# A change to a kernel

A Trainium2 kernel in raw Bass. Each change is traced through the code before it is run; then its result is given, and at the end why.

## The inputs

From the reference program:

~~~python
kernel_name = 'mk_macaron_d1_jaxref_r2_2e8390'
~~~

The reference program's inputs, by name, type and shape:

~~~text
L0_attn_x: float32 [8, 2048, 512]
L0_attn_x_proj_w: float32 [96, 512]
L0_attn_x_proj_b: float32 [96]
L0_attn_dt_proj_w: float32 [512, 64]
L0_attn_dt_proj_b: float32 [512]
L0_attn_A_log: float32 [512, 16]
L0_ffn_W_r: float32 [512, 512]
L0_ffn_W_k: float32 [512, 512]
L0_ffn_W_v: float32 [512, 512]
L0_ffn_mu_r: float32 [512]
L0_ffn_mu_k: float32 [512]
~~~

## The kernel

This version passes the check below.

~~~python
from contextlib import ExitStack
import concourse.bass as bass
from concourse import mybir
F32 = mybir.dt.float32
ALU = mybir.AluOpType
ACT = mybir.ActivationFunctionType
P = 128
T = 512
TT = T // P
D = 512
DG = D // P
N = 16
RANK = 64
PROJ = RANK + 2 * N
EPS = 1e-5
RING = 4
BG = 4
PER_BATCH = 4
WEIGHTS_LOADED = 16 * 11
PHASES = 4 * N
def some(piece, lag, *ks):
    return [(piece, k, lag) for k in ks]
ORDER = [
    some("V2", 3, 3) + some("K1", 0, 0),
    some("K1", 0, 1, 2),
    some("K1", 0, 3) + some("R1", 0, 0),
    some("R1", 0, 1, 2),
    some("R1", 0, 3) + some("V1", 0, 0),
    some("V1", 0, 1) + some("T2", 2, 0, 1) + some("V1", 0, 2),
    some("T2", 2, 2, 3) + some("V1", 0, 3),
    some("K2", 2, 0),
    some("K2", 2, 1, 2),
    some("K2", 2, 3) + some("Z", 0, 0, 1),
    some("Z", 0, 2, 3) + some("R2", 2, 0),
    some("P", 0, 0) + some("R2", 2, 1),
    some("C", 0, 0) + some("D", 0, 0, 1) + some("R2", 2, 2),
    some("D", 0, 2, 3) + some("R2", 2, 3),
    some("T1", -1, 0, 1) + some("V2", 2, 0) + some("T1", -1, 2),
    some("T1", -1, 3) + some("V2", 2, 1, 2),
]
PE_STEPS = {"T": 1, "Z": 1, "K": DG, "R": DG, "V": DG, "P": DG, "C": 1, "D": 1}
ACT_STEPS = {"T": 2, "Z": 1, "K": 2, "R": 1, "V": 0, "P": 2, "C": 1, "D": 2}
STATS_SLOT = 10
KIND = {"1": 0, "2": 1, "Z": 2}
LAGS = range(-1, 4)
def timetable():
    pe, act, dve = ([[] for _ in range(PHASES)] for _ in range(3))
    pool = [[] for _ in range(N)]
    filled_at, read_at = {}, {}
    for slot, pieces in enumerate(ORDER):
        steps = [(lag, p, k, s) for p, k, lag in pieces for s in range(PE_STEPS[p[0]])]
        for r, (lag, p, k, s) in enumerate(steps):
            phase = 4 * slot + r * 4 // len(steps)
            pe[phase].append((lag, p, k, s))
            filled_at[p, k] = lag * PHASES + phase
    in_turn = sorted(filled_at, key=lambda piece: filled_at[piece] % PHASES)
    def place(table, at, *what):
        while len(table[at % PHASES]) >= 2:
            at += 1
        table[at % PHASES].append((at // PHASES,) + what)
        return at
    def give_pool(at, what, k):
        slot = at // 4 + 1
        pool[slot % N].append((slot // N, what, k, 0))
        return 4 * slot - 1
    for p, k in in_turn:
        at = filled_at[p, k]
        for s in range(ACT_STEPS[p[0]]):
            at = place(act, at + (p[0] == "K" and s == 1), p, k, s)
        read_at[p, k] = at
    for g in range(DG):
        read_at["E", g] = place(act, read_at["D", g] + 1, "E", g, 0)
    at = max(read_at["E", g] for g in range(DG)) + 1
    act[at % PHASES].insert(0, (at // PHASES, "L", 0, 0))
    give_pool(at, "dt", 0)
    for p, k in in_turn:
        if p[0] == "T":
            for s in range(2):
                read_at[p, k] = place(dve, read_at[p, k], p, k, s)
        if p[0] == "V":
            at = place(dve, max(filled_at[p, k], read_at["R" + p[1], k]), p, k, 0)
            read_at[p, k] = give_pool(at, "A" + p[1], k)
    for kind, at in (("2", 2 * PHASES + 4), ("Z", read_at["V1", TT - 1] + 1), ("1", -PHASES + 4 * STATS_SLOT)):
        for s in range(TT + 1):
            at = place(dve, at, "S" + kind, 0, s)
        give_pool(at, "N" + kind, 0)
    return pe, act, dve, pool
class Step:
    def __init__(self, i, turn, chunks):
        self.i, self.turn, self.chunks = i, turn, chunks
    def has(self, lag):
        return 0 <= self.i - lag < self.chunks
    def due(self, entries):
        return [(p, k, s, self.i - lag) for lag, p, k, s in entries if self.has(lag)]
def bank_table(chunks):
    table = {}
    for i in range(-1, chunks + 3):
        for piece, k, lag in (p for pieces in ORDER for p in pieces):
            if 0 <= i - lag < chunks:
                table[i - lag, piece, k] = len(table)
    return table
def macaron_kernel(nc, x, ident, wr_t, wk_t, wv_t, mu_r, mu_k, xp_t, xp_b, dt_t, dt_b, a_log, scratch, out):
    chunks = x.shape[0]
    fills = bank_table(chunks)
    pe_share, act_share, dve_share, pool_share = timetable()
    fills_per_chunk = sum(len(p) for p in ORDER)
    assert chunks % PER_BATCH == 0 and chunks >= 8 and (PER_BATCH * fills_per_chunk) % RING == 0
    with ExitStack() as ctx:
        def sb(name, shape):
            return ctx.enter_context(nc.sbuf_tensor(name, shape, F32))
        def ps(name, shape):
            return ctx.enter_context(nc.psum_tensor(name, shape, F32))
        rates = {}
        def sem(name, per_chunk=0):
            s = ctx.enter_context(nc.semaphore(name))
            rates[name] = (s, per_chunk)
            return name
        eye = sb("eye", [P, P])
        w_r = sb("w_r", [P, DG, D])
        w_k = sb("w_k", [P, DG, D])
        w_v = sb("w_v", [P, DG, D])
        w_x = sb("w_x", [P, DG, PROJ])
        w_dt = sb("w_dt", [RANK + 1, D])
        b_x = sb("b_x", [PROJ, 1])
        mu = sb("mu", [P, 2, DG])
        one_mu = sb("one_mu", [P, 2, DG])
        neg_a = sb("neg_a", [P, DG, N])
        zero = sb("zero", [P, DG])
        minus_half = sb("minus_half", [P, TT])
        xs = sb("xs", [P, RING, TT, D])
        xn = sb("xn", [P, TT, D])
        mixed = sb("mixed", [P, 2, 2, DG, T + 1])
        key = sb("key", [P, DG, T])
        gate = sb("gate", [P, TT, D])
        gated = sb("gated", [P, 2, D])
        z_t = sb("z_t", [P, DG, T])
        dt_r = sb("dt_r", [RANK + 1, T])
        bc_t = sb("bc_t", [2 * N, T])
        bc_tok = sb("bc_tok", [P, 2, TT, 2 * N])
        dt = sb("dt", [P, 2, DG, T])
        u = sb("u", [P, DG, T])
        relu_z = mixed[:, 1, 1, :, 0:T]
        b_all = sb("b_all", [P, 2, BG, T])
        dbx = sb("dbx", [P, 2, DG, T])
        h = sb("h", [P, 2, DG, T])
        state = sb("state", [P, N, DG])
        stats = sb("stats", [P, 3, TT, 6])
        mean_var = sb("mean_var", [P, 3, TT, 2])
        neg_mean = sb("neg_mean", [P, 3, TT])
        rstd = sb("rstd", [P, 3, TT])
        ring = ps("ring", [P, RING, 512])
        dec = ps("dec", [P, 2, 512])
        h_tok = ps("h_tok", [P, 2, 512])
        weights_in = sem("weights_in")
        consts = sem("consts")
        a_exp = sem("a_exp")
        x_in = [sem(f"x_in{b}", 4) for b in range(RING)]
        stored = sem("stored", 16)
        scratch_in = sem("scratch_in", 16)
        b_in = [sem(f"b_in{b}", 32) for b in range(2)]
        filled = sem("filled", fills_per_chunk)
        done = [sem(f"done{b}", fills_per_chunk / RING) for b in range(RING)]
        bn_done = [sem(f"bn_done{k}", TT) for k in range(3)]
        stats_ready = [sem(f"stats_ready{k}", TT) for k in range(3)]
        small = [sem(f"small{k}", 3) for k in range(3)]
        normed = [sem(f"normed{k}", TT) for k in range(3)]
        turned = sem("turned", 2 * DG)
        carried = sem("carried", 2)
        squared = sem("squared", 2 * DG)
        x_added = sem("x_added", 2 * TT)
        exp_done = sem("exp_done", DG)
        log_done = sem("log_done", DG)
        dt_ready = sem("dt_ready", DG)
        u_ready = sem("u_ready", DG)
        dbx_ready = sem("dbx_ready", N)
        saved = sem("saved", N)
        dec_ready = sem("dec_ready", N * DG)
        scanned = sem("scanned", N * DG)
        h_turned = sem("h_turned", N * TT)
        summed = sem("summed", N * TT)
        def S(name):
            return rates[name][0]
        def wait(eng, it, name, value):
            s, per_chunk = rates[name]
            if it.turn is not None:
                eng.wait_ge(s, it.turn * int(PER_BATCH * per_chunk) + value)
            elif value > 0:
                eng.wait_ge(s, value)
        def ffn_number(kind, j):
            if kind == 0:
                return j if j <= 2 else 2 * j - 2
            return min(2 * j + 3, chunks + j)
        def bank(j, piece, k):
            return fills[j, piece, k] % RING
        def wait_filled(eng, it, j, piece, k):
            wait(eng, it, filled, fills[j, piece, k] + 1)
        def wait_done(eng, it, j, piece, k):
            f = fills[j, piece, k]
            wait(eng, it, done[f % RING], f // RING + 1)
        def transposed_before(it, slot):
            last = 0
            for i in (it.i - 1, it.i):
                for pieces in ORDER[:slot if i == it.i else N]:
                    for piece, k, lag in pieces:
                        if piece[0] in "TZ" and (i - lag, piece, k) in fills:
                            last = fills[i - lag, piece, k] + 1
            return last
        def program(eng, body):
            for i in range(-1, 3):
                body(Step(i, None, chunks))
            with eng.Fori(0, (chunks - PER_BATCH) // PER_BATCH) as turn:
                for i in range(3, 3 + PER_BATCH):
                    body(Step(i, turn, chunks))
            for i in range(chunks - 1, chunks + 3):
                body(Step(i, None, chunks))
        block = ctx.enter_context(nc.Block())
        @block.sync
        def _(sp):
            for dst, src in ((eye[:], ident), (mu[:, 0], mu_r), (mu[:, 1], mu_k), (b_x[:], xp_b),
                             (neg_a[:], a_log), (w_k[:], wk_t), (w_r[:], wr_t), (w_v[:], wv_t), (w_x[:], xp_t),
                             (w_dt[0:RANK, :], dt_t), (w_dt[RANK:RANK + 1, :], dt_b)):
                sp.dma_start(dst, src).then_inc(S(weights_in), 16)
            def load_b(it, j, group):
                half = group % 2
                wait(sp, it, dbx_ready, N * j + BG * (group - 1))
                rows = scratch[j % 2, BG * group:BG * (group + 1), :].unsqueeze(0).broadcast_to([P, BG, T])
                sp.dma_start(b_all[:, half], rows).then_inc(S(b_in[half]), 16)
            def dram_chunk(tensor, it, j):
                chunk = tensor[j] if it.turn is None else tensor[it.turn * PER_BATCH + j]
                return chunk.rearrange("(t p) d -> p t d", p=P)
            def body(it):
                if it.has(3):
                    j = it.i - 3
                    wait(sp, it, x_added, TT * (ffn_number(1, j) + 1))
                    sp.dma_start(dram_chunk(out, it, j), xs[:, j % RING]).then_inc(S(stored), 16)
                    wait(sp, it, stored, 16 * (j + 1))
                if it.has(-1):
                    j = it.i + 1
                    sp.dma_start(xs[:, j % RING], dram_chunk(x, it, j)).then_inc(S(x_in[j % RING]), 16)
                if it.has(1):
                    load_b(it, it.i - 1, 2)
                    load_b(it, it.i - 1, 3)
                if it.has(0):
                    j = it.i
                    wait_done(sp, it, j, "P", 0)
                    wait(sp, it, b_in[1], 32 * (j - 1))
                    sp.dma_start(scratch[j % 2], bc_t[0:N, :]).then_inc(S(scratch_in), 16)
                    wait(sp, it, scratch_in, 16 * (j + 1))
                    load_b(it, j, 0)
                    load_b(it, j, 1)
            program(sp, body)
            sp.wait_ge(S(stored), 16 * chunks)
        @block.gpsimd
        def _(pool):
            pool.memset(zero[:], 0.0)
            pool.memset(minus_half[:], -0.5)
            pool.memset(mixed[:, :, :, :, T:T + 1], 0.0)
            pool.wait_ge(S(weights_in), WEIGHTS_LOADED)
            pool.tensor_scalar(one_mu[:], mu[:], -1.0, 1.0, ALU.mult, ALU.add)
            pool.tensor_scalar(w_v[:], w_v[:], 0.25, None, ALU.mult)
            pool.wait_ge(S(a_exp), 1)
            pool.tensor_scalar(neg_a[:], neg_a[:], -1.0, None, ALU.mult).then_inc(S(consts), 1)
            def normalize(it, j, kind, slot):
                wait(pool, it, stats_ready[kind], TT * (j + 1))
                pool.tensor_scalar(neg_mean[:, kind], mean_var[:, kind, :, 0], -1.0, None, ALU.mult).then_inc(
                    S(small[kind]), 1)
                pool.tensor_scalar(rstd[:, kind], mean_var[:, kind, :, 1], EPS, None, ALU.add).then_inc(
                    S(small[kind]), 1)
                wait(pool, it, small[kind], 3 * j + 2)
                pool.tensor_tensor(rstd[:, kind], rstd[:, kind], minus_half[:], ALU.pow).then_inc(S(small[kind]), 1)
                wait(pool, it, small[kind], 3 * j + 3)
                wait(pool, it, filled, transposed_before(it, slot))
                for t in range(TT):
                    pool.tensor_scalar(xn[:, t], xs[:, j % RING, t], neg_mean[:, kind, t:t + 1],
                                       rstd[:, kind, t:t + 1], ALU.add, ALU.mult).then_inc(S(normed[kind]), 1)
            def add(it, j, which, t):
                wait_done(pool, it, j, "V" + which, t)
                pool.tensor_tensor(xs[:, j % RING, t], xs[:, j % RING, t], gated[:, t % 2], ALU.add).then_inc(
                    S(x_added), 1)
            def step_sizes(it, j):
                for g in range(DG):
                    wait(pool, it, log_done, DG * j + g + 1)
                    pool.tensor_tensor(dt[:, j % 2, g], dt[:, j % 2, g], relu_z[:, g], ALU.add).then_inc(
                        S(dt_ready), 1)
            def driving_terms(it, j):
                wait(pool, it, dbx_ready, N * j)
                for g in range(DG):
                    wait(pool, it, dt_ready, DG * j + g + 1)
                    pool.tensor_tensor(u[:, g], dt[:, j % 2, g], z_t[:, g], ALU.mult).then_inc(S(u_ready), 1)
            def save_state(j, n):
                pool.tensor_copy(state[:, n, :], h[:, n % 2, :, T - 1]).then_inc(S(saved), 1)
            def drive(it, j, n):
                wait(pool, it, scanned, DG * (N * j + n - 1))
                if n >= 2:
                    save_state(j, n - 2)
                elif j > 0:
                    save_state(j - 1, n - 2 + N)
                if n == 0:
                    wait(pool, it, u_ready, DG * (j + 1))
                if n % BG == 0:
                    group = n // BG
                    wait(pool, it, b_in[group % 2], 32 * j + 16 * (group // 2 + 1))
                b_n = b_all[:, (n // BG) % 2, n % BG].unsqueeze(1).broadcast_to([P, DG, T])
                pool.tensor_tensor(dbx[:, n % 2], u[:], b_n, ALU.mult).then_inc(S(dbx_ready), 1)
            def body(it):
                for slot in range(N):
                    for what, k, _, j in it.due(pool_share[slot]):
                        if what[0] == "A":
                            add(it, j, what[1], k)
                        if what[0] == "N":
                            normalize(it, j, KIND[what[1]], slot)
                        if what == "dt":
                            step_sizes(it, j)
                    if it.has(1):
                        drive(it, it.i - 1, slot)
                if it.has(0):
                    driving_terms(it, it.i)
            program(pool, body)
        @block.scalar
        def _(act):
            act.wait_ge(S(weights_in), WEIGHTS_LOADED)
            act.activation(neg_a[:], neg_a[:], ACT.Exp).then_inc(S(a_exp), 1)
            act.wait_ge(S(consts), 2)
            def decay(it, j, n, g):
                unit = n * DG + g
                if n == 0:
                    wait(act, it, dt_ready, DG * j + g + 1)
                wait(act, it, scanned, N * DG * j + unit - 1)
                act.activation(dec[:, unit % 2], dt[:, j % 2, g], ACT.Exp,
                               scale=neg_a[:, g, n:n + 1]).then_inc(S(dec_ready), 1)
            def first_x_prev(it, j, kind):
                q = ffn_number(kind, j)
                if j > 0:
                    wait(act, it, turned, DG * (ffn_number(kind, j - 1) + 1))
                for rk in range(2):
                    ins = act.copy(mixed[:, kind, rk, :, 0],
                                   zero[:] if j % PER_BATCH == 0 else mixed[:, kind, rk, :, T])
                ins.then_inc(S(carried), 1)
                wait(act, it, carried, q + 1)
            def read_bank(it, j, piece, k, step):
                b = bank(j, piece, k)
                src, free, what = ring[:, b], S(done[b]), piece[0]
                if step == 0:
                    if what == "T" and k == 0:
                        first_x_prev(it, j, KIND[piece[1]])
                    if what == "Z" and k == 0:
                        wait(act, it, u_ready, DG * j)
                    if what == "P":
                        wait(act, it, scratch_in, 16 * j)
                    if what == "C":
                        wait(act, it, summed, N * TT * (j - 1))
                    wait_filled(act, it, j, piece, k)
                if what == "T":
                    ins = act.activation(mixed[:, KIND[piece[1]], step, k, 1:T + 1], src, ACT.Copy,
                                         scale=one_mu[:, step, k:k + 1])
                    if step == 1:
                        ins.then_inc(S(turned), 1)
                elif what == "K" and step == 0:
                    act.activation(key[:, k], src, ACT.Relu).then_inc(free, 1)
                elif what == "K":
                    wait_done(act, it, j, piece, k)
                    act.activation(key[:, k], key[:, k], ACT.Square).then_inc(S(squared), 1)
                elif what == "R":
                    act.activation(gate[:, k], src, ACT.Tanh, scale=0.5).then_inc(free, 1)
                elif what == "Z":
                    act.copy(z_t[:, k], src).then_inc(free, 1)
                elif what == "P" and step == 0:
                    act.activation(dt_r[0:RANK, :], src[0:RANK], ACT.Identity, bias=b_x[0:RANK])
                elif what == "P":
                    act.activation(bc_t[:], src[RANK:PROJ], ACT.Identity, bias=b_x[RANK:PROJ]).then_inc(free, 1)
                elif what == "C":
                    act.copy(bc_tok[:, j % 2], src[:, 0:TT * 2 * N].rearrange("p (t c) -> p t c", t=TT)).then_inc(
                        free, 1)
                elif what == "D" and step == 0:
                    act.activation(dt[:, j % 2, k], src, ACT.Abs)
                elif what == "D":
                    act.activation(relu_z[:, k], src, ACT.Relu).then_inc(free, 1)
            def exponential(it, j, g):
                wait_done(act, it, j, "D", g)
                act.activation(dt[:, j % 2, g], dt[:, j % 2, g], ACT.Exp, scale=-1.0).then_inc(S(exp_done), 1)
            def logarithms(it, j):
                for g in range(DG):
                    wait(act, it, exp_done, DG * j + g + 1)
                    act.activation(dt[:, j % 2, g], dt[:, j % 2, g], ACT.Ln, bias=1.0).then_inc(S(log_done), 1)
            def body(it):
                for phase in range(PHASES):
                    if it.has(1):
                        decay(it, it.i - 1, phase // 4, phase % 4)
                    for piece, k, step, j in it.due(act_share[phase]):
                        if piece == "E":
                            exponential(it, j, k)
                        elif piece == "L":
                            logarithms(it, j)
                        else:
                            read_bank(it, j, piece, k, step)
            program(act, body)
        @block.vector
        def _(dve):
            dve.memset(dt_r[RANK:RANK + 1, :], 1.0).then_inc(S(consts), 1)
            dve.wait_ge(S(consts), 2)
            def scan(it, j, n, g):
                unit = n * DG + g
                if g == 0:
                    wait(dve, it, dbx_ready, N * j + n + 1)
                    wait(dve, it, h_turned, TT * (N * j + n - 1))
                    wait(dve, it, saved, N * j + n - 1)
                wait(dve, it, dec_ready, N * DG * j + unit + 1)
                dve.tensor_tensor_scan(h[:, n % 2, g], dec[:, unit % 2], dbx[:, n % 2, g],
                                       0.0 if j % PER_BATCH == 0 else state[:, n, g:g + 1],
                                       ALU.mult, ALU.add).then_inc(S(scanned), 1)
            def sum_column(it, j, m, t):
                unit = m * TT + t
                if m == 0 and t == 0:
                    wait_done(dve, it, j, "C", 0)
                    wait(dve, it, normed[2], TT * (j + 1))
                wait(dve, it, h_turned, N * TT * j + unit + 1)
                wait(dve, it, summed, N * TT * j + unit - TT + 1)
                dve.scalar_tensor_tensor(
                    out=xs[:, j % RING, t], in0=h_tok[:, unit % 2], scalar=bc_tok[:, j % 2, t, N + m:N + m + 1],
                    in1=xs[:, j % RING, t], op0=ALU.mult, op1=ALU.add).then_inc(S(summed), 1)
            def statistics(it, j, kind, step):
                if step == 0 and kind == 0:
                    wait(dve, it, x_in[j % RING], 16 * (j // RING + 1))
                if step == 0 and kind == 1:
                    wait(dve, it, summed, N * TT * (j + 1))
                if step == 0 and kind == 2:
                    wait(dve, it, x_added, TT * (ffn_number(0, j) + 1))
                if step < TT:
                    wait(dve, it, stats_ready[kind], TT * j)
                    dve.bn_stats(stats[:, kind, step], xs[:, j % RING, step]).then_inc(S(bn_done[kind]), 1)
                else:
                    wait(dve, it, normed[kind], TT * j)
                    for t in range(TT):
                        wait(dve, it, bn_done[kind], TT * j + t + 1)
                        dve.bn_aggr(mean_var[:, kind, t], stats[:, kind, t]).then_inc(S(stats_ready[kind]), 1)
            def mix(it, j, piece, k, step):
                kind, b = KIND[piece[1]], bank(j, piece, k)
                wait(dve, it, turned, DG * ffn_number(kind, j) + k + 1)
                dst = mixed[:, kind, step, k, 0:T]
                ins = dve.scalar_tensor_tensor(out=dst, in0=ring[:, b], scalar=mu[:, step, k:k + 1], in1=dst,
                                               op0=ALU.mult, op1=ALU.add)
                if step == 1:
                    ins.then_inc(S(done[b]), 1)
            def gate_value(it, j, which, k):
                b = bank(j, "V" + which, k)
                wait_filled(dve, it, j, "V" + which, k)
                wait_done(dve, it, j, "R" + which, k)
                wait(dve, it, x_added, TT * ffn_number(KIND[which], j) + k - 1)
                dve.scalar_tensor_tensor(out=gated[:, k % 2], in0=gate[:, k], scalar=1.0, in1=ring[:, b],
                                         op0=ALU.add, op1=ALU.mult).then_inc(S(done[b]), 1)
            def body(it):
                for phase in range(PHASES):
                    n, unit = phase // 4, phase % 4
                    if it.has(1):
                        scan(it, it.i - 1, n, unit)
                    if n and it.has(1):
                        sum_column(it, it.i - 1, n - 1, unit)
                    if n == 0 and it.has(2):
                        sum_column(it, it.i - 2, N - 1, unit)
                    for piece, k, step, j in it.due(dve_share[phase]):
                        if piece[0] == "S":
                            statistics(it, j, KIND[piece[1]], step)
                        if piece[0] == "T":
                            mix(it, j, piece, k, step)
                        if piece[0] == "V":
                            gate_value(it, j, piece[1], k)
            program(dve, body)
        @block.tensor
        def _(pe):
            pe.wait_ge(S(weights_in), WEIGHTS_LOADED)
            pe.wait_ge(S(consts), 2)
            def turn_h(it, j, m, t):
                unit = m * TT + t
                if t == 0:
                    wait(pe, it, scanned, DG * (N * j + m + 1))
                wait(pe, it, summed, N * TT * j + unit - 1)
                for g in range(DG):
                    ins = pe.transpose(h_tok[:, unit % 2, g * P:(g + 1) * P],
                                       h[:, m % 2, g, t * P:(t + 1) * P], eye[:])
                ins.then_inc(S(h_turned), 1)
            def operands(piece, k, c):
                cols = slice(k * P, (k + 1) * P)
                kind = KIND.get(piece[-1])
                if piece[0] == "K":
                    return w_k[:, c, cols], mixed[:, kind, 1, c, 0:T]
                if piece[0] == "R":
                    return mixed[:, kind, 0, c, cols], w_r[:, c]
                if piece[0] == "V":
                    return key[:, c, cols], w_v[:, c]
                return w_x[:, c], z_t[:, c]
            def fill_bank(it, j, piece, k, step):
                f, b = fills[j, piece, k], bank(j, piece, k)
                what, dst = piece[0], ring[:, bank(j, piece, k)]
                cols = slice(k * P, (k + 1) * P)
                if step == 0:
                    wait(pe, it, done[b], f // RING)
                    if what in "TZ":
                        wait(pe, it, normed[KIND[piece[-1]]], TT * (j + 1))
                    if what == "K" and k == 0:
                        for g in range(DG):
                            wait_done(pe, it, j, "T" + piece[1], g)
                    if what == "V" and k == 0:
                        wait(pe, it, squared, DG * (ffn_number(KIND[piece[1]], j) + 1))
                    if what == "P":
                        for g in range(DG):
                            wait_done(pe, it, j, "Z", g)
                    if what == "C":
                        wait_done(pe, it, j, "P", 0)
                if what in "TZ":
                    for t in range(TT):
                        ins = pe.transpose(dst[:, t * P:(t + 1) * P], xn[:, t, cols], eye[:])
                elif what == "C":
                    for t in range(TT):
                        ins = pe.transpose(dst[:, t * 2 * N:(t + 1) * 2 * N], bc_t[:, t * P:(t + 1) * P],
                                           eye[0:2 * N, 0:2 * N])
                elif what == "D":
                    ins = pe.matmul(dst, w_dt[:, cols], dt_r[:], start=True, stop=True)
                else:
                    stationary, moving = operands(piece, k, step)
                    ins = pe.matmul(dst[0:PROJ] if what == "P" else dst, stationary, moving,
                                    start=(step == 0), stop=(step == DG - 1))
                if step == PE_STEPS[what] - 1:
                    ins.then_inc(S(filled), 1)
            def body(it):
                for phase in range(PHASES):
                    n, unit = phase // 4, phase % 4
                    if n and it.has(1):
                        turn_h(it, it.i - 1, n - 1, unit)
                    if n == 0 and it.has(2):
                        turn_h(it, it.i - 2, N - 1, unit)
                    for piece, k, step, j in it.due(pe_share[phase]):
                        fill_bank(it, j, piece, k, step)
            program(pe, body)
def kernel(L0_attn_x, L0_attn_x_proj_w, L0_attn_x_proj_b, L0_attn_dt_proj_w, L0_attn_dt_proj_b, L0_attn_A_log,
           L0_ffn_W_r, L0_ffn_W_k, L0_ffn_W_v, L0_ffn_mu_r, L0_ffn_mu_k):
    import concourse.bacc as bacc
    import numpy as np
    from concourse.bass_utils import run_bass_kernel_spmd
    def rows(w):
        w = np.asarray(w)
        return np.ascontiguousarray(w.reshape(-1, P, w.shape[1]).transpose(1, 0, 2))
    x = np.asarray(L0_attn_x)
    batch, length, _ = x.shape
    assert length == 4 * T
    arrays = {
        "x": np.ascontiguousarray(x.reshape(batch * length // T, T, D)),
        "ident": np.eye(P, dtype=np.float32),
        "wr_t": rows(np.asarray(L0_ffn_W_r).T),
        "wk_t": rows(np.asarray(L0_ffn_W_k).T),
        "wv_t": rows(np.asarray(L0_ffn_W_v).T),
        "mu_r": np.ascontiguousarray(np.asarray(L0_ffn_mu_r).reshape(DG, P).T),
        "mu_k": np.ascontiguousarray(np.asarray(L0_ffn_mu_k).reshape(DG, P).T),
        "xp_t": rows(np.asarray(L0_attn_x_proj_w).T),
        "xp_b": np.ascontiguousarray(np.asarray(L0_attn_x_proj_b).reshape(PROJ, 1)),
        "dt_t": np.ascontiguousarray(np.asarray(L0_attn_dt_proj_w).T),
        "dt_b": np.ascontiguousarray(np.asarray(L0_attn_dt_proj_b).reshape(1, D)),
        "a_log": rows(np.asarray(L0_attn_A_log)),
    }
    nc = bacc.Bacc("TRN2", target_bir_lowering=False, num_devices=1)
    args = {name: nc.dram_tensor(f"in_{name}", a.shape, mybir.dt.from_np(a.dtype), kind="ExternalInput").ap()
            for name, a in arrays.items()}
    scratch = nc.dram_tensor("scratch_b", (2, N, T), F32, kind="Internal").ap()
    out = nc.dram_tensor("out_y", arrays["x"].shape, F32, kind="ExternalOutput").ap()
    macaron_kernel(nc, **args, scratch=scratch, out=out)
    got = run_bass_kernel_spmd(nc, [{f"in_{name}": a for name, a in arrays.items()}], core_ids=[0])
    return got.results[0]["out_y"].reshape(batch, length, D)
~~~

## The check

Each version is built for the chip and then run in the instruction-level simulator with its race detector on. The run must end, and the outputs must be finite and agree with the reference within bounds. A version can fail by a data race, a semaphore race, a deadlock, NaN or inf, wrong values, a read of memory that it has not written, or a refusal by the build. The simulator fills memory that was never written with NaN and refuses most reads of bytes that still belong to an earlier tile.

## Change 1, to the kernel above

~~~diff
--- before.py
+++ after.py
@@ -83,7 +83,9 @@
     for kind, at in (("2", 2 * PHASES + 4), ("Z", read_at["V1", TT - 1] + 1), ("1", -PHASES + 4 * STATS_SLOT)):
         for s in range(TT + 1):
             at = place(dve, at, "S" + kind, 0, s)
-        give_pool(at, "N" + kind, 0)
+        at = give_pool(at, "N" + kind, 0) + 2
+        for s in range(TT):
+            at = place(act, at, "N" + kind, 0, s)
     return pe, act, dve, pool
 class Step:
     def __init__(self, i, turn, chunks):
@@ -126,7 +128,10 @@
         one_mu = sb("one_mu", [P, 2, DG])
         neg_a = sb("neg_a", [P, DG, N])
         zero = sb("zero", [P, DG])
+        eps = sb("eps", [P, TT])
         minus_half = sb("minus_half", [P, TT])
+        minus_one = sb("minus_one", [P, TT])
+        ones = sb("ones", [P, DG])
         xs = sb("xs", [P, RING, TT, D])
         xn = sb("xn", [P, TT, D])
         mixed = sb("mixed", [P, 2, 2, DG, T + 1])
@@ -146,8 +151,9 @@
         state = sb("state", [P, N, DG])
         stats = sb("stats", [P, 3, TT, 6])
         mean_var = sb("mean_var", [P, 3, TT, 2])
-        neg_mean = sb("neg_mean", [P, 3, TT])
         rstd = sb("rstd", [P, 3, TT])
+        shift = sb("shift", [P, 3, TT])
+        spare = sb("spare", [P, 1])
         ring = ps("ring", [P, RING, 512])
         dec = ps("dec", [P, 2, 512])
         h_tok = ps("h_tok", [P, 2, 512])
@@ -162,7 +168,7 @@
         done = [sem(f"done{b}", fills_per_chunk / RING) for b in range(RING)]
         bn_done = [sem(f"bn_done{k}", TT) for k in range(3)]
         stats_ready = [sem(f"stats_ready{k}", TT) for k in range(3)]
-        small = [sem(f"small{k}", 3) for k in range(3)]
+        small = [sem(f"small{k}", 4) for k in range(3)]
         normed = [sem(f"normed{k}", TT) for k in range(3)]
         turned = sem("turned", 2 * DG)
         carried = sem("carried", 2)
@@ -197,11 +203,11 @@
         def wait_done(eng, it, j, piece, k):
             f = fills[j, piece, k]
             wait(eng, it, done[f % RING], f // RING + 1)
-        def transposed_before(it, slot):
+        def transposed_before(it, phase):
             last = 0
             for i in (it.i - 1, it.i):
-                for pieces in ORDER[:slot if i == it.i else N]:
-                    for piece, k, lag in pieces:
+                for entries in pe_share[:phase if i == it.i else PHASES]:
+                    for lag, piece, k, _ in entries:
                         if piece[0] in "TZ" and (i - lag, piece, k) in fills:
                             last = fills[i - lag, piece, k] + 1
             return last
@@ -220,9 +226,10 @@
                              (neg_a[:], a_log), (w_k[:], wk_t), (w_r[:], wr_t), (w_v[:], wv_t), (w_x[:], xp_t),
                              (w_dt[0:RANK, :], dt_t), (w_dt[RANK:RANK + 1, :], dt_b)):
                 sp.dma_start(dst, src).then_inc(S(weights_in), 16)
-            def load_b(it, j, group):
+            def wait_b_used(it, j, group):
+                wait(sp, it, dbx_ready, N * j + BG * (group - 1))
+            def load_b(j, group):
                 half = group % 2
-                wait(sp, it, dbx_ready, N * j + BG * (group - 1))
                 rows = scratch[j % 2, BG * group:BG * (group + 1), :].unsqueeze(0).broadcast_to([P, BG, T])
                 sp.dma_start(b_all[:, half], rows).then_inc(S(b_in[half]), 16)
             def dram_chunk(tensor, it, j):
@@ -238,41 +245,46 @@
                     j = it.i + 1
                     sp.dma_start(xs[:, j % RING], dram_chunk(x, it, j)).then_inc(S(x_in[j % RING]), 16)
                 if it.has(1):
-                    load_b(it, it.i - 1, 2)
-                    load_b(it, it.i - 1, 3)
+                    for group in (2, 3):
+                        wait_b_used(it, it.i - 1, group)
+                        load_b(it.i - 1, group)
                 if it.has(0):
                     j = it.i
+                    wait_b_used(it, j, 0)
                     wait_done(sp, it, j, "P", 0)
                     wait(sp, it, b_in[1], 32 * (j - 1))
                     sp.dma_start(scratch[j % 2], bc_t[0:N, :]).then_inc(S(scratch_in), 16)
                     wait(sp, it, scratch_in, 16 * (j + 1))
-                    load_b(it, j, 0)
-                    load_b(it, j, 1)
+                    load_b(j, 0)
+                    wait_b_used(it, j, 1)
+                    load_b(j, 1)
             program(sp, body)
             sp.wait_ge(S(stored), 16 * chunks)
         @block.gpsimd
         def _(pool):
             pool.memset(zero[:], 0.0)
+            pool.memset(eps[:], EPS)
             pool.memset(minus_half[:], -0.5)
+            pool.memset(minus_one[:], -1.0)
+            pool.memset(ones[:], 1.0)
             pool.memset(mixed[:, :, :, :, T:T + 1], 0.0)
             pool.wait_ge(S(weights_in), WEIGHTS_LOADED)
             pool.tensor_scalar(one_mu[:], mu[:], -1.0, 1.0, ALU.mult, ALU.add)
             pool.tensor_scalar(w_v[:], w_v[:], 0.25, None, ALU.mult)
             pool.wait_ge(S(a_exp), 1)
             pool.tensor_scalar(neg_a[:], neg_a[:], -1.0, None, ALU.mult).then_inc(S(consts), 1)
-            def normalize(it, j, kind, slot):
+            def scale_and_shift(it, j, kind):
                 wait(pool, it, stats_ready[kind], TT * (j + 1))
-                pool.tensor_scalar(neg_mean[:, kind], mean_var[:, kind, :, 0], -1.0, None, ALU.mult).then_inc(
+                wait(pool, it, normed[kind], TT * j)
+                pool.tensor_tensor(rstd[:, kind], mean_var[:, kind, :, 1], eps[:], ALU.add).then_inc(
                     S(small[kind]), 1)
-                pool.tensor_scalar(rstd[:, kind], mean_var[:, kind, :, 1], EPS, None, ALU.add).then_inc(
+                pool.tensor_tensor(shift[:, kind], mean_var[:, kind, :, 0], minus_one[:], ALU.mult).then_inc(
                     S(small[kind]), 1)
-                wait(pool, it, small[kind], 3 * j + 2)
+                wait(pool, it, small[kind], 4 * j + 2)
                 pool.tensor_tensor(rstd[:, kind], rstd[:, kind], minus_half[:], ALU.pow).then_inc(S(small[kind]), 1)
-                wait(pool, it, small[kind], 3 * j + 3)
-                wait(pool, it, filled, transposed_before(it, slot))
-                for t in range(TT):
-                    pool.tensor_scalar(xn[:, t], xs[:, j % RING, t], neg_mean[:, kind, t:t + 1],
-                                       rstd[:, kind, t:t + 1], ALU.add, ALU.mult).then_inc(S(normed[kind]), 1)
+                wait(pool, it, small[kind], 4 * j + 3)
+                pool.tensor_tensor(shift[:, kind], shift[:, kind], rstd[:, kind], ALU.mult).then_inc(
+                    S(small[kind]), 1)
             def add(it, j, which, t):
                 wait_done(pool, it, j, "V" + which, t)
                 pool.tensor_tensor(xs[:, j % RING, t], xs[:, j % RING, t], gated[:, t % 2], ALU.add).then_inc(
@@ -288,7 +300,7 @@
                     wait(pool, it, dt_ready, DG * j + g + 1)
                     pool.tensor_tensor(u[:, g], dt[:, j % 2, g], z_t[:, g], ALU.mult).then_inc(S(u_ready), 1)
             def save_state(j, n):
-                pool.tensor_copy(state[:, n, :], h[:, n % 2, :, T - 1]).then_inc(S(saved), 1)
+                pool.tensor_tensor(state[:, n, :], h[:, n % 2, :, T - 1], ones[:], ALU.mult).then_inc(S(saved), 1)
             def drive(it, j, n):
                 wait(pool, it, scanned, DG * (N * j + n - 1))
                 if n >= 2:
@@ -304,15 +316,15 @@
                 pool.tensor_tensor(dbx[:, n % 2], u[:], b_n, ALU.mult).then_inc(S(dbx_ready), 1)
             def body(it):
                 for slot in range(N):
+                    if it.has(1):
+                        drive(it, it.i - 1, slot)
                     for what, k, _, j in it.due(pool_share[slot]):
                         if what[0] == "A":
                             add(it, j, what[1], k)
                         if what[0] == "N":
-                            normalize(it, j, KIND[what[1]], slot)
+                            scale_and_shift(it, j, KIND[what[1]])
                         if what == "dt":
                             step_sizes(it, j)
-                    if it.has(1):
-                        drive(it, it.i - 1, slot)
                 if it.has(0):
                     driving_terms(it, it.i)
             program(pool, body)
@@ -375,6 +387,12 @@
                     act.activation(dt[:, j % 2, k], src, ACT.Abs)
                 elif what == "D":
                     act.activation(relu_z[:, k], src, ACT.Relu).then_inc(free, 1)
+            def normalize(it, j, kind, t, phase):
+                if t == 0:
+                    wait(act, it, small[kind], 4 * (j + 1))
+                    wait(act, it, filled, transposed_before(it, phase))
+                act.activation(xn[:, t], xs[:, j % RING, t], ACT.Identity, scale=rstd[:, kind, t:t + 1],
+                               bias=shift[:, kind, t:t + 1]).then_inc(S(normed[kind]), 1)
             def exponential(it, j, g):
                 wait_done(act, it, j, "D", g)
                 act.activation(dt[:, j % 2, g], dt[:, j % 2, g], ACT.Exp, scale=-1.0).then_inc(S(exp_done), 1)
@@ -391,6 +409,8 @@
                             exponential(it, j, k)
                         elif piece == "L":
                             logarithms(it, j)
+                        elif piece[0] == "N":
+                            normalize(it, j, KIND[piece[1]], step, phase)
                         else:
                             read_bank(it, j, piece, k, step)
             program(act, body)
@@ -429,9 +449,10 @@
                     wait(dve, it, stats_ready[kind], TT * j)
                     dve.bn_stats(stats[:, kind, step], xs[:, j % RING, step]).then_inc(S(bn_done[kind]), 1)
                 else:
-                    wait(dve, it, normed[kind], TT * j)
+                    wait(dve, it, small[kind], 4 * j)
+                    wait(dve, it, bn_done[kind], TT * (j + 1))
+                    dve.memset(spare[:], 0.0)
                     for t in range(TT):
-                        wait(dve, it, bn_done[kind], TT * j + t + 1)
                         dve.bn_aggr(mean_var[:, kind, t], stats[:, kind, t]).then_inc(S(stats_ready[kind]), 1)
             def mix(it, j, piece, k, step):
                 kind, b = KIND[piece[1]], bank(j, piece, k)
@@ -497,13 +518,11 @@
                     if what in "TZ":
                         wait(pe, it, normed[KIND[piece[-1]]], TT * (j + 1))
                     if what == "K" and k == 0:
-                        for g in range(DG):
-                            wait_done(pe, it, j, "T" + piece[1], g)
+                        wait_done(pe, it, j, "T" + piece[1], DG - 1)
                     if what == "V" and k == 0:
                         wait(pe, it, squared, DG * (ffn_number(KIND[piece[1]], j) + 1))
                     if what == "P":
-                        for g in range(DG):
-                            wait_done(pe, it, j, "Z", g)
+                        wait_done(pe, it, j, "Z", DG - 1)
                     if what == "C":
                         wait_done(pe, it, j, "P", 0)
                 if what in "TZ":
@@ -511,8 +530,8 @@
                         ins = pe.transpose(dst[:, t * P:(t + 1) * P], xn[:, t, cols], eye[:])
                 elif what == "C":
                     for t in range(TT):
-                        ins = pe.transpose(dst[:, t * 2 * N:(t + 1) * 2 * N], bc_t[:, t * P:(t + 1) * P],
-                                           eye[0:2 * N, 0:2 * N])
+                        ins = pe.matmul(dst[:, t * 2 * N:(t + 1) * 2 * N], bc_t[:, t * P:(t + 1) * P],
+                                        eye[0:2 * N, 0:2 * N], start=True, stop=True)
                 elif what == "D":
                     ins = pe.matmul(dst, w_dt[:, cols], dt_r[:], start=True, stop=True)
                 else:
~~~

### Trace

1. The diff, hunk by hunk.
 - `timetable`: four `"N"+kind` ACT entries per kind, placed from two phases past the value `give_pool` returns.
 - New tiles `eps`, `minus_one`, `ones`, `shift`, `spare`; `neg_mean` goes. `small` now counts 4 per chunk.
 - `transposed_before` walks `pe_share` by phase instead of `ORDER` by slot.
 - SP: the `dbx_ready` wait moves out of `load_b`, with group 0's ahead of the scratch store.
 - Pool: `normalize` becomes `scale_and_shift` (`rstd`, `shift`), `save_state` multiplies by `ones`, and `drive` moves ahead of the slot's other work.
 - ACT: new `normalize` writes `xn` from `xs`, increments `normed`.
 - DVE: the final statistics step waits on `small`, then on all `bn_done`, and writes `spare`.
 - PE: single waits on the last T or Z bank; C becomes matmuls.

2. The schedule decides the ACT order, so it is run by hand. The last PE step of each piece lands at `4*slot + r*4//len(steps)`. Slot 5 has 10 steps: T2,0 is 21 and T2,1 is 22. Slot 6: T2,2 and T2,3 at 24, V1,3 at 27. Slot 9: K2,3 at 38, Z0 at 38, Z1 at 39. Slot 10: Z2 and Z3 at 40, R2,0 at 43. Slot 11 (8 steps): P at 45, R2,1 at 47. Slot 12 (7 steps): C 48, D0 48, D1 49, R2,2 at 51. Slot 13 (6 steps): D2 52, D3 52, R2,3 at 55. Slot 14 (7 steps): T1,0 and T1,1 at 56, V2,0 at 58, T1,2 at 59. Slot 15: T1,3 at 60.

3. ACT table before the new entries, at most two per phase.
 - K1: 3 to 10, one entry each; R1: 11, 13, 15, 17. T2: 21,21,22,22,24,24,25,25.
 - K2: 31 to 36, then 38 and 39; Z: 38, 39, 40, 40. R2,0: 43.
 - P has two steps: 45, 45. R2,1: 47. C: 48. D0: 48 and 49. D1: 49 and 50. R2,2: 51. D2: 52, 52. D3: 53, 53. R2,3: 55. T1,0: 56, 56. T1,1: 57, 57. T1,2: 59, 59. T1,3: 60, 60.
 - E: E0 starts at 49+1 = 50 and fits. E1 goes to 51. E2 starts at 53, which is full, so 54; E3 also 54. L is inserted at 55.
 So phases 48 to 57 each hold exactly two entries. Phase 46 is empty, 47 holds one, 58 is empty.

4. Kind "2": statistics begin at 128+4. DVE phases 4,4,5,5,6 give absolute 134, `give_pool` slot 34, returned 135, plus 2 is 137, phase 9. Phases 9, 10, 11 and 12 each have room. The first T2 transpose is at 21, so all four precede it. `transposed_before(it, 9)` ends at T1,3 of the previous step, the last reader of the old `xn`. Consistent.

5. Kind "Z": V1,3 is placed on DVE at 27 and `give_pool` returns 27, so statistics take 28,28,29,29,30. `give_pool(30)` is slot 8, returned 31, start 33. Entries land at 33, 34, 35, 36, ahead of Z0 at 38 and behind T2,3 at 24. The margin is two phases, but the order holds.

6. Kind "1": start is -64+40 = -24. DVE phases 40 to 42 hold no T or V work, giving -24,-24,-23,-23,-22. `give_pool(-22)`: -22//4+1 = -6+1 = -5, slot 11 with lag -1, returned -21. Plus 2 is -19, phase 45. Now `place(act, at, "N1", 0, s)`:
 - s=0: phase 45 is full (P twice), so 46.
 - s=1: 46 has one, so 46.
 - s=2: 46 is full; 47 has R2,1 alone, so 47.
 - s=3: 47 is now full, and 48 through 57 are full by step 3, so it lands at 58, absolute -6, lag -1.
 Thus the fourth normalization stands after the ACT entries for T1,0 and T1,1 at 56 and 57.

7. Is an ACT entry at 58 too late? Take the first step, i=-1, chunk 0. ACT's `due` keeps only lag -1 entries: N1 s=0,1 (46), s=2 (47), T1,0 (56), T1,1 (57), N1 s=3 (58), and so on. The first three `normalize` calls raise `normed[0]` to 3. Their waits are met: SP loads chunk 0 into `xs`, DVE statistics give `stats_ready[0]` 4, Pool gives `small[0]` 4, and `transposed_before` is 0 there, so no `filled` wait is emitted.
 At phase 56 `read_bank` runs `first_x_prev`, whose `carried` wait ACT itself satisfies, then `wait_filled` for T1,0: `fills[0,"T1",0]` is 0, so it needs `filled` ≥ 1.

8. Who raises `filled`? PE's first piece at i=-1 is T1,0. `fill_bank` executes `wait(pe, it, normed[KIND[piece[-1]]], TT * (j + 1))`, `normed[0]` ≥ 4, before its transposes. Only ACT's `normalize` increments `normed[0]` now; the Pool increments were deleted. ACT stops before the fourth, and PE before the first fill. It is a closed cycle within two instruction streams. The Trainium skill describes each engine as having its own instruction stream with ScalarE's queue strict FIFO, so ACT cannot reach the phase-58 entry past its blocked wait.

9. Could the table have been miscounted by one? Any single room among 48 to 55 would save it. 48: C, D0 s0. 49: D0 s1, D1 s0. 50: D1 s1, E0. 51: R2,2, E1. 52: D2 twice. 53: D3 twice. 54: E2, E3. 55: L, R2,3. 56 and 57: T1,0 and T1,1 twice. None is open. The K offset `p[0] == "K" and s == 1` moves nothing here, since K2,3 ends at 39. The entries of lags 0 to 2 occupy the modular table even though i=-1 does not execute them.

10. Remaining places, briefly. `eps`, `minus_one` and `ones` are memset by Pool. Their first readers are Pool instructions behind waits. `shift` and `rstd` are chained by `small` at 4j+2, 4j+3 and 4j+4. Their next overwrite waits for `normed[kind]` ≥ 4j. `xs` writers follow the reads: V adds follow T through PE, and `sum_column` waits for `normed[2]`. The C matmuls with `start=True` use disjoint columns and never accumulate across one another, so cleared bits do no harm. The last-bank T or Z waits lean on ordered DVE or ACT updates. The moved SP wait for group 0 asks for dbx of the previous chunk, which needs nothing from the new store. New SBUF is a few dozen bytes per partition. No earlier refusal is visible: the operands are [P, 4] pairs or [P, 1] pointers.

11. Weighing: the T1 cycle occurs on every schedule, in the first warm-up step, before any output or later hazard can arise. The forecast is a deadlock: ACT waiting for `filled`, PE waiting for `normed[0]` to reach 4.

Verdict before the run: it deadlocks (chance of passing: 3 in 100).

### Result

The version deadlocked.

~~~text
DeadlockException: Deadlock detected!
simulate(): machine quiescent with 65 timeline(s) still parked — deadlock:
  core 0 I-1470: parked on SemWait { wait: SyncWait { sync_type: semaphore, id: 111, ant_name: Some("filled"), wait_mode: sem_ge_imm, wait_value: Some(1), wait_reg: None }, receive_overhead_ns: 8 }
  core 0 I-334: parked on SemWait { wait: SyncWait { sync_type: semaphore, id: 112, ant_name: Some("done0"), wait_mode: sem_ge_imm, wait_value: Some(4), wait_reg: None }, receive_overhead_ns: 35 }
[cut]
~~~

## Trying a fix

Steps 6 to 8 found this fault: `filled` ≥ 1 in the message is ACT's wait at T1,0, phase 56, ahead of the fourth N1 entry at 58. The repair must place all four earlier; moving `STATS_SLOT` does so without touching the shared phase limit.

~~~diff
--- before.py
+++ after.py
@@ -41,5 +41,5 @@
 PE_STEPS = {"T": 1, "Z": 1, "K": DG, "R": DG, "V": DG, "P": DG, "C": 1, "D": 1}
 ACT_STEPS = {"T": 2, "Z": 1, "K": 2, "R": 1, "V": 0, "P": 2, "C": 1, "D": 2}
-STATS_SLOT = 10
+STATS_SLOT = 9
 KIND = {"1": 0, "2": 1, "Z": 2}
 LAGS = range(-1, 4)
~~~

Kind 1 statistics move to free DVE phases 36 to 38, and `give_pool(-26)` picks slot 10 and returns -25. N1 starts at -23, so it lands at 41, 41, 42, 42, all empty and before phase 56. Z2 and Z3 fill at 40, so `transposed_before` still protects `xn`. The x load depends only on pieces near the step's start. The main risk is a second fault that the deadlock hid, such as in the spare write. Chance of passing: 86 in 100.

The patched version passed the check.

The pass confirms that all four kind "1" normalizations now precede ACT's T1 reads, and the patch cures the fault in the simulator (not run on a chip). It gives up one slot of slack for the x load. "The x load depends only on pieces near the step's start" is false: SP's stream first waits through the previous step's P, `scratch_in` and `dbx_ready` waits. A higher phase limit for the N entries would be another place.

## Why change 1 failed

The deciding rule is that a wait in an in-order stream must not stand ahead of the increment that its producer needs. It comes from the code, with the skill's separate instruction streams and strict FIFO ScalarE. In the kernel before the change, Pool's own stream did the normalization, so no increment of `normed` stood in ACT's stream behind one of ACT's waits. The other printed park, `done0` ≥ 4, is likely Pool's `add` for V1,0 (fill 12, bank 0), downstream. A chip would hang too (not run).

The trace in hindsight. The forecast was right, and by the real cause. Step 6 decided it, and steps 7 and 8 closed the cycle; step 9's recount of phases 48 to 57 holds. The trace named no second fault. Of what step 10 cleared, the matmuls for C and the last-bank waits were never reached in the failing run, while the Pool chain ran for the first chunk's kind "1" at least, since ACT's normalizations wait on it. The patched version differs by one constant and leaves all those lines as they are, so its pass supports step 10 there, for the simulator only. No step rested on left-out lines.

To carry over. When work that produces a semaphore moves into another engine's generated timetable, compute where its last entry lands after full phases push it on, and compare that with the first entry of the same engine that waits on a consumer of that work.
